# A change to a kernel

A Trainium2 kernel in raw Bass. Each change is traced through the code before it is run; then its result is given, and at the end why.

## The inputs

From the reference program:

~~~python
kernel_name = 'mk_seq_preln_d1_jaxref_r4_8b9ab8'
~~~

The reference program's inputs, by name, type and shape:

~~~text
L0_attn_x: float32 [2, 1024, 512]
L0_attn_Wq: float32 [512, 64]
L0_attn_Wk: float32 [512, 64]
L0_attn_Wv: float32 [512, 128]
L0_attn_Wo: float32 [128, 512]
L0_attn_Wb: float32 [512, 64]
L0_attn_bb: float32 [64]
L0_attn_Wd: float32 [512, 64]
L0_attn_bd: float32 [64]
L0_ffn_w1: float32 [1408, 512]
L0_ffn_w2: float32 [1408, 512]
L0_ffn_w3: float32 [512, 1408]
~~~

## The kernel

This version passes the check below. Parts that the changes do not touch are left out, as marked.

~~~python
import concourse.bass as bass
from concourse import mybir
from contextlib import ExitStack
class Steps:
    def __init__(self):
        self.n = 0
    def next(self):
        self.n += 1
        return self.n
def build_gated_delta_ternary_ffn(nc, x, Wq, Wk, Wv, Wo, Wb, bb, Wd, bd, w1, w2, w3, out):
    f32, f16, u32 = mybir.dt.float32, mybir.dt.float16, mybir.dt.uint32
    ALU, ACT, AX = mybir.AluOpType, mybir.ActivationFunctionType, mybir.AxisListType
    B, T, D = x.shape
    K, V, H = Wq.shape[1], Wv.shape[1], w1.shape[0]
    P = 128
    C = T // P
    DT, HT = D // P, H // P
    G = C // 2
    NL = 7
    FRONT = C
    QUICK = (0, 1, 3)
    GATED = 4
    LN_EPS, Q_EPS = 1e-5, 1e-8
    WN = HT * D
    QU = 4
    SL = WN // QU
    XS = 2048.0
    HS = 64.0
    ROUND = 1.5 * 2.0 ** 23
    QS = 3
# ... lines 31 to 36 left out
    with ctx:
        def sb(name, shape, dt=f32):
            return ctx.enter_context(nc.sbuf_tensor(name, shape, dt))
        def pb(name, dt=f32, n=512):
            return ctx.enter_context(nc.psum_tensor(name, [P, n], dt))
        def sem(name):
            return ctx.enter_context(nc.semaphore(name))
        x_sb = sb("x_sb", [P, B, C, D])
        XT = DT * 512
# ... lines 46 to 54 left out
        X = sb("X", [P, NL, 2 * P])
        tot = sb("tot", [P, 2, P])
        tmk = sb("tmk", [P, 2, 2 * 2 * P])
        xn = sb("xn", [P, 2, B, D])
        xn2 = sb("xn2", [P, B, D])
        xs = sb("xs", [P, B, 2, D], f16)
        xnT = sb("xnT", [P, 2, DT, B, P])
# ... lines 62 to 80 left out
        GT = sb("GT", [P, P])
        own = sb("own", [P, 2, P])
        S = sb("S", [P, V])
# ... lines 84 to 92 left out
            def __init__(self, flat):
                self.sp = flat[:, 0:2 * P].rearrange("p (a n) -> p a n", a=2)
                self.e_b, self.e_d, self.z_abs, self.z_pos, self.z_ln, self.u_1 = (
                    flat[:, n * P:(n + 1) * P] for n in range(2, 8))
# ... lines 97 to 100 left out
        bank = [pb(f"ffn{n}") for n in range(3)]
# ... lines 102 to 110 left out
        w_in = [[sem(f"w{n + 1}_load{h}") for h in range(2)] for n in range(3)]
        weights_in, wv_in, wo_in = sem("weights_in"), sem("wv_in"), sem("wo_in")
        bias_in = sem("bias_in")
        consts, filled, masks_made = sem("consts"), sem("filled"), sem("masks_made")
        resid_ready = sem("resid_ready")
        pool_steps, dve_steps, act_steps = sem("pool_steps"), sem("dve_steps"), sem("act_steps")
        stats_ready, rstd_ready = sem("stats_ready"), sem("rstd_ready")
        xn0_ready, xn1_ready = sem("xn0_ready"), sem("xn1_ready")
        steps_done = sem("steps_done")
        tile_T = sem("tile_T")
        xnT0_ready, xnT1_ready = sem("xnT0_ready"), sem("xnT1_ready")
        proj_done, v_done, v_stored = sem("proj_done"), sem("v_done"), sem("v_stored")
        z_copied, z_ready, beta_ready, u_ready = (sem("z_copied"), sem("z_ready"), sem("beta_ready"),
                                                  sem("u_ready"))
        stored = sem("stored")
        abs_done, abs_summed, sums_spread = sem("abs_done"), sem("abs_summed"), sem("sums_spread")
        ABS = (slice(0, 2), slice(2, 3))
        ABS_ACT, ABS_ACT_DONE = (3, 4, 2, 5, 6, 7, 8, 9), (6, 8)
        rounded12, rounded3 = sem("rounded12"), sem("rounded3")
        pool_rounded12, pool_rounded3 = sem("pool_rounded12"), sem("pool_rounded3")
        quantised12, quantised3 = sem("quantised12"), sem("quantised3")
        w12_in = [sem(f"w12_in{n}") for n in range(QS)]
        w3_in = [sem(f"w3_in{n}") for n in range(QS)]
        own_ready = sem("own_ready")
        factors_ready, chain_ready, levels_done = sem("factors_ready"), sem("chain_ready"), sem("levels_done")
        scores_ready, gt_ready, o_done = sem("scores_ready"), sem("gt_ready"), sem("o_done")
        state_ready, oT_ready, attn_done = sem("state_ready"), sem("oT_ready"), sem("attn_done")
        stats2_ready, rstd2_ready, xn2_ready = sem("stats2_ready"), sem("rstd2_ready"), sem("xn2_ready")
        xhi_ready, xlo0_ready, xlo1_ready, xT_in = (sem("xhi_ready"), sem("xlo0_ready"), sem("xlo1_ready"),
                                                    sem("xT_in"))
        gate_done, up_done = sem("gate_done"), sem("up_done")
        sig_ready, hid_ready, hi_ready, lo_ready = (sem("sig_ready"), sem("hid_ready"), sem("hi_ready"),
                                                    sem("lo_ready"))
        down_done, y_ready, y_stored = sem("down_done"), sem("y_ready"), sem("y_stored")
        def steady(c):
            return c - len([q for q in QUICK if q < c])
        def kept(c, a, b):
            return store[:, c, a * P:b * P]
        def FG(c, l):
            if l == 0:
                return kept(c, 1, 3)
            return X_odd[:, l - 1, :] if c == 1 else X[:, l - 1, :]
        def F(c, l):
            return FG(c, l)[:, 0:P]
        def Gk(c, l):
            return FG(c, l)[:, P:2 * P]
        def halves(c):
            return xs_odd if c % 2 else xs
        def query_beta(c):
            return store[:, c, :].rearrange("p (a n) -> p a n", n=P)[:, 0:4:3, :]
        def key_decay(c):
            return kept(c, 1, 3).rearrange("p (a n) -> p a n", a=2)
        def half(b):
            return slice(b * K, (b + 1) * K)
        def second(ap, l):
            return ap.rearrange("p (n two h) -> p n two h", two=2, h=2 ** l)[:, :, 1, :]
        def level(ap, l):
            return ap.rearrange("p (n h) -> p n h", h=2 ** l)
        off = [0]
        for l in range(NL):
            off.append(off[-1] + P // 2 ** (l + 1))
        def tot_of(c, l):
            return tot[:, c % 2, off[l - 1]:off[l]]
        def factors(c, l):
            n = P // 2 ** (l + 1)
            at = 2 * (2 * P - P // 2 ** l * 2)
            return tmk[:, c % 2, at:at + 4 * n]
        def scratch(c):
            return (scratch_front if c < GATED else scratch_late)[c % 2]
        def turned(c):
            return xnT[:, c % 2, :, :, :]
        def t_bank(c, b):
            return bank[b]
        def z_bank(c):
            return bank[2]
        def wo_bank(c, b):
            return bank[b] if c == 0 else pab[b]
        def sums_at(which):
            return (lev, pd)[which][:, ABS[which]]
        UNITS = HT + DT
        LAST = (G - 1, DT - 1)
        PE_AFTER = {"levels": (2, 7), "o": (4, 9), "wo": (5, 10)}
        DVE_AFTER = {"chain0": (0, 5), "chain1": (0, 5), "masks": (2, 7), "state": (4, 9),
                     "resid": (5, 11), "norm2": (5, 11), "apply": (6, 12), "xlo": (7, 12)}
        ACT_AFTER = {"gt": (2, 7), "oT": (4, 9), "xhi": (7, 12)}
        POOL_AFTER = {"fetch": (0, 3), "norm2": (6, 11), "xlo": (7, 12)}
        W12_FRONT = 3
        W12_AT = {0: (3, 4), 1: (5, 6), 2: (7, 8), 3: (9, 10)}
        W3_AT = {4: (0, 1), 5: (2, 3), 6: (4, 5), 7: (6, 7), 8: (8, 9), 9: (10,)}
        R12_AT = {0: (7,), 1: (8,)}
        R12_POOL, R3_POOL = (9, 10), (4, 5, 6, 7)
        R3_AT = {2: (0, 1), 3: (2, 3)}
        EXPS_AT = {(0, 11): (4, 5), (0, 13): (6,), (1, 12): (7,)}
        GATES_AT = {(0, 11): (4,), (0, 12): (5,), (0, 14): (6,), (1, 13): (7,)}
        R3_CUT = (0, 5 * P, H)
        def stages(after, u):
            return [(s, k) for s in after for k in range(2) if after[s][k] == u]
        def tile(c, b):
            return x_sb[:, b, c, :]
        def xT_tile(c, b):
            at = 2 * (c % 2) + b
            return xT[:, c // 2, :, :, at * P:(at + 1) * P].rearrange("p s t n -> p (s t) n")
        def tiles(ap):
            return ap.rearrange("p (t n) -> p t n", t=DT)
        carried = Steps()
        def carry_wait():
            n = carried.next()
            nc.vector.memset(idle[:, n - 1:n], 0.0)
        block = ctx.enter_context(nc.Block())
        @block.sync
        def _(sp_):
            def load_x(c):
                for b in range(B):
                    sp_.dma_start(x_sb[:, b, c, :], x_v[:, b, c, :]
                                  ).then_inc(xb_in[c][b], 16)
            def load_w(n, h):
                if n < 2:
                    at = slice(0, 6) if h == 0 else slice(6, HT)
                    sp_.dma_start(nat[n].rearrange("p (j c) -> p j c", j=HT)[:, at, :], wn_v[n][:, at, :]
                                  ).then_inc(w_in[n][h], 16)
                else:
                    at = slice(2 * h, 2 * h + 2)
                    sp_.dma_start(nat[2].rearrange("p (t r) -> p t r", t=DT)[:, at, :], w3_v[:, at, :]
                                  ).then_inc(w_in[n][h], 16)
            load_x(0)
            for dst, w in ((wqk[:, :, 0:K], Wq), (wqk[:, :, K:2 * K], Wk), (wbd[:, :, 0:K], Wb),
                           (wbd[:, :, K:2 * K], Wd)):
                sp_.dma_start(dst, w.rearrange("(t p) k -> p t k", p=P)).then_inc(weights_in, 16)
            load_x(1)
            load_x(2)
            sp_.dma_start(wv[:, :, :], Wv.rearrange("(t p) k -> p t k", p=P)).then_inc(wv_in, 16)
            load_x(3)
            load_w(0, 0)
            load_w(0, 1)
            load_x(4)
            load_w(1, 0)
            load_x(5)
            load_w(1, 1)
            sp_.dma_start(wo[:, :], Wo).then_inc(wo_in, 16)
            load_w(2, 0)
            load_w(2, 1)
            load_x(6)
            load_x(7)
            def turn_x(c):
                for b in range(B):
                    sp_.wait_ge((xlo0_ready, xlo1_ready)[b], c + 1)
                    sp_.dma_start_transpose(xT_tile(c, b), halves(c)[:, b, :, :].rearrange("p s n -> p (s n)")
                                            ).then_inc(xT_in, 16)
            def turn_w12(j):
                sp_.wait_ge(quantised12, j + 1)
                sp_.dma_start_transpose(w12T[:, :, j * P:(j + 1) * P],
                                        q12[:, j % QS, :, :].rearrange("p a n -> p (a n)")
                                        ).then_inc(w12_in[j % QS], 16)
            def turn_w3(j):
                sp_.wait_ge(quantised3, j + 1)
                if j == 0:
                    sp_.wait_ge(stored, GATED)
                sp_.dma_start_transpose(w3T[:, j, :].rearrange("p (t n) -> p t n", t=DT), q3[:, j % QS, :]
                                        ).then_inc(w3_in[j % QS], 16)
            def store_y(g, m):
                if (g, m) == LAST:
                    for h in range(2):
                        cols = slice(h * D // 2, (h + 1) * D // 2)
                        sp_.wait_ge(y_ready, 4 * g + m + 1 + h)
                        sp_.dma_start(out_v[:, m % 2, 2 * g + m // 2, cols],
                                      x_sb[:, m % 2, 2 * g + m // 2, cols]).then_inc(y_stored, 16)
                    return
                sp_.wait_ge(y_ready, 4 * g + m + 1)
                sp_.dma_start(out_v[:, m % 2, 2 * g + m // 2, :],
                              x_sb[:, m % 2, 2 * g + m // 2, :]).then_inc(y_stored, 16)
            turn_x(0)
            turn_w12(0)
            turn_x(1)
            for j in range(1, W12_FRONT):
                turn_w12(j)
            for g in range(G):
                for u in range(UNITS):
                    if g == 0:
                        for j in W12_AT.get(u, ()):
                            turn_w12(j)
                        for j in W3_AT.get(u, ()):
                            turn_w3(j)
                    if g < G - 1:
                        for s, k in stages(DVE_AFTER, u):
                            if s == "xlo":
                                turn_x(2 * g + 2 + k)
                    if u >= HT:
                        store_y(g, u - HT)
            sp_.wait_ge(y_stored, 16 * (4 * G + 1))
        @block.gpsimd
        def _(pool):
            st = Steps()
            def link(ins):
                ins.then_inc(pool_steps, 1)
                pool.wait_ge(pool_steps, st.next())
# ... lines 306 to 322 left out
            def rstd(c, n, mv, rs, scale, after=None):
                var = mv[:, c, :, 1]
                link(nc.gpsimd.tensor_tensor(ve[:, n, :], var, rconst[:, 0, :], ALU.add))
                link(nc.gpsimd.tensor_tensor(rs0[:, n, :], ve[:, n, :], rconst[:, 1, :], ALU.pow))
                link(nc.gpsimd.tensor_tensor(rs1[:, n, 0, :], rs0[:, n, :], rs0[:, n, :], ALU.mult))
                link(nc.gpsimd.tensor_tensor(rs1[:, n, 1, :], rs1[:, n, 0, :], ve[:, n, :], ALU.mult))
                link(nc.gpsimd.tensor_scalar(rs1[:, n, 0, :], rs1[:, n, 1, :], -0.5 * scale, 1.5 * scale,
                                             ALU.mult, ALU.add))
                return nc.gpsimd.tensor_tensor(rs[:, c, :], rs1[:, n, 0, :], rs0[:, n, :], ALU.mult)
            def norm(c):
                pool.wait_ge(stats_ready, steady(c) + 1)
                link(rstd(c, c, mv, rs, 1.0))
                nc.gpsimd.tensor_scalar(shift[:, c:c + 1], mv[:, c, 0, 0:1], rs[:, c, 0:1], -1.0,
                                        ALU.mult, ALU.mult).then_inc(rstd_ready, 1)
# ... lines 337 to 350 left out
            def fetch(c):
# ... lines 352 to 354 left out
                for l in range(NL):
                    t = (kept(c, 3, 4) if l == 0 else tot_of(c, l)).rearrange("p (n two) -> p n two", two=2)
                    m = factors(c, l).rearrange("p (a n two) -> p a n two", a=2, two=2)
                    prod = nc.gpsimd.tensor_tensor(tot_of(c, l + 1), t[:, :, 0], t[:, :, 1], ALU.mult)
# ... lines 359 to 366 left out
            def round12(j):
                for n in range(2):
                    at = nat[n][:, j * D:(j + 1) * D]
                    done = nc.gpsimd.tensor_scalar(at, at, inv[:, n:n + 1], ROUND, ALU.mult, ALU.add)
                done.then_inc(pool_rounded12, 1)
            def round3(k):
                t, h = k % DT, k // DT
                at = nat[2][:, t * H + R3_CUT[h]:t * H + R3_CUT[h + 1]]
                nc.gpsimd.tensor_scalar(at, at, inv[:, 2:3], ROUND, ALU.mult, ALU.add).then_inc(pool_rounded3, 1)
            def norm2(c):
                pool.wait_ge(stats2_ready, c + 1)
                rstd(c, C + c, mv2, rs2, XS).then_inc(rstd2_ready, 1)
            def attn(s, c):
                if s == "fetch":
                    fetch(c)
                if s == "norm2":
                    norm2(c)
                if s == "xlo":
                    xlo(c)
            def xlo(c):
                if c > 1:
                    pool.wait_ge(xT_in, 16 * B * (c - 1))
                pool.wait_ge(xhi_ready, B * c + 1)
                nc.gpsimd.tensor_tensor(halves(c)[:, 0, 1, :], xn2[:, 0, :], halves(c)[:, 0, 0, :],
                                        ALU.subtract).then_inc(xlo0_ready, 1)
            make_masks(range(3, NL))
# ... lines 393 to 423 left out
                    gates(6)
                fetch(2 * g + 3)
                norm2(2 * g + 2)
                xlo(2 * g + 2)
                norm2(2 * g + 3)
                xlo(2 * g + 3)
                if g == 1:
                    gates(7)
        @block.scalar
        def _(act):
            st = Steps()
            def link(ins):
                ins.then_inc(act_steps, 1)
                act.wait_ge(act_steps, st.next())
            for b in range(B):
                nc.scalar.dma_start(bias[half(b), 0:1], bb.rearrange("(k o) -> k o", o=1)).then_inc(bias_in, 16)
                nc.scalar.dma_start(bias[half(b), 1:2], bd.rearrange("(k o) -> k o", o=1)).then_inc(bias_in, 16)
            nc.scalar.preload_act_table_set("natural_log_exp_and_others")
            def evacuate_T(c):
                act.wait_ge(tile_T, 2 * c + 1)
                if c > 1:
                    act.wait_ge(v_done, c - 1)
                nc.scalar.activation(turned(c)[:, :, 0, :], tiles(t_bank(c, 0)[:, :]), ACT.Copy
                                     ).then_inc(xnT0_ready, 1)
                if c == C - 1:
                    return
                act.wait_ge(tile_T, 2 * c + 2)
                nc.scalar.activation(turned(c)[:, :, 1, :], tiles(t_bank(c, 1)[:, :]), ACT.Copy
                                     ).then_inc(xnT1_ready, 1)
            def guess(c):
                for b in range(B):
                    root = rs0[:, c, b:b + 1]
                    act.wait_ge(var_ready, B * QUICK.index(c) + b + 1)
                    link(nc.scalar.activation(root, mv[:, c, b, 1:2], ACT.Ln, bias=rconst[:, 0, 0:1]))
                    nc.scalar.activation(root, root, ACT.Exp, scale=-0.5).then_inc(guess_ready, 1)
            def guess2(c):
                root = rs0[:, C + c, :]
                act.wait_ge(stats2_ready, c + 1)
                link(nc.scalar.activation(root, mv2[:, c, :, 1], ACT.Ln, bias=rconst[:, 0, 0:1]))
                nc.scalar.activation(root, root, ACT.Exp, scale=-0.5).then_inc(guess2_ready, 1)
            def vcopy(c):
                act.wait_ge(v_done, c + 1)
                nc.scalar.activation(kept(c, 4, 6), pd[:, 0:B * V], ACT.Copy).then_inc(v_stored, 1)
            def apply(c):
                act.wait_ge(rstd_ready, steady(c) + 1)
                if c > 1:
                    act.wait_ge(tile_T, 2 * c - 3)
                nc.scalar.activation(xn[:, c % 2, 0, :], tile(c, 0), ACT.Identity, scale=rs[:, c, 0:1],
                                     bias=shift[:, c:c + 1]).then_inc(xn0_ready, 1)
            def zcopy(c):
                act.wait_ge(proj_done, c + 1)
                z = z_bank(c)[:, :].rearrange("p (a b n) -> p a b n", a=2, b=B)
                for b in range(B):
                    nc.scalar.activation(query_beta(c)[half(b), :, :], z[0:K, :, b, :], ACT.Copy)
                    copied = nc.scalar.activation(key_decay(c)[half(b), :, :], z[K:2 * K, :, b, :], ACT.Copy)
                copied.then_inc(z_copied, 1)
            def exps(c):
                s = scratch(c)
                act.wait_ge(z_copied, c + 1)
                if c > 1:
                    act.wait_ge(stored, c - 1)
                nc.scalar.activation(s.z_abs, kept(c, 2, 3), ACT.Abs, bias=bias[:, 1:2])
                link(nc.scalar.activation(s.e_b, kept(c, 3, 4), ACT.Exp, scale=-1.0, bias=bias[:, 0:1]))
                link(nc.scalar.activation(s.e_d, s.z_abs, ACT.Exp, scale=-1.0))
                nc.scalar.activation(s.z_ln, s.e_d, ACT.Ln, bias=ones[:, 0:1]).then_inc(z_ready, 1)
            def absum(i):
                n, q = i // QU, i % QU
                act.wait_ge(w_in[n][q // 2], 16)
                k = ABS_ACT.index(i)
                if k > 1:
                    act.wait_ge(abs_done, k - 1)
                nc.scalar.activation(abs_out[k % 2], tiles(nat[n][:, q * SL:(q + 1) * SL]), ACT.Abs,
                                     accum_out=abs_part[:, n, q:q + 1]).then_inc(abs_done, 1)
            def sign12(j):
                if j in R12_POOL:
                    act.wait_ge(pool_rounded12, R12_POOL.index(j) + 1)
                else:
                    act.wait_ge(rounded12, j + 1)
                if j >= QS:
                    act.wait_ge(w12_in[j % QS], 16 * (j // QS))
                for n in range(2):
                    done = nc.scalar.activation(q12[:, j % QS, n, :], nat[n][:, j * D:(j + 1) * D], ACT.Sign,
                                                bias=unround[:, 0:1])
                done.then_inc(quantised12, 1)
            def sign3(j):
                if j < 5:
                    act.wait_ge(rounded3, DT)
                else:
                    act.wait_ge(pool_rounded3, DT)
                if j == 0:
                    act.wait_ge(xT_in, 16 * B * 2)
                if j >= QS:
                    act.wait_ge(w3_in[j % QS], 16 * (j // QS))
                nc.scalar.activation(tiles(q3[:, j % QS, :]),
                                     nat[2].rearrange("p (t r) -> p t r", t=DT)[:, :, j * P:(j + 1) * P], ACT.Sign,
                                     bias=unround[:, 0:1]).then_inc(quantised3, 1)
            def attn(s, c):
                if s == "gt" and c < C - 1:
                    act.wait_ge(levels_done, c + 1)
                    nc.scalar.activation(GT[:, :].rearrange("p (b n) -> p b n", b=B), gt_at, ACT.Copy).then_inc(gt_ready, 1)
                if s == "oT":
                    act.wait_ge(o_done, c + 1)
                    if c > 0:
                        act.wait_ge(attn_done, c)
                    nc.scalar.activation(oT[:, :, :], oc[:, :].rearrange("p (b n) -> p b n", b=B)[:, :, 0:P],
                                         ACT.Copy).then_inc(oT_ready, 1)
                if s == "xhi":
                    if c > 1:
                        act.wait_ge(xT_in, 16 * B * (c - 1))
                    if c == 1:
                        act.wait_ge(tile_T, 2 * 7)
                    if c == 3:
                        for n in range(QS):
                            act.wait_ge(w3_in[n], 16 * len(range(n, HT, QS)))
                    for b in range(B):
                        act.wait_ge(xn2_ready, B * c + b + 1)
                        nc.scalar.activation(halves(c)[:, b, 0, :], xn2[:, b, :], ACT.Copy).then_inc(xhi_ready, 1)
            act.wait_ge(filled, 1)
            act.wait_ge(consts, 1)
            guess(0)
            evacuate_T(0)
            guess(1)
            zcopy(0)
            evacuate_T(1)
            act.wait_ge(bias_in, 64)
            link(nc.scalar.activation(bias[:, 0:1], bias[:, 0:1], ACT.Copy, scale=-1.0))
            exps(0)
            apply(2)
            vcopy(0)
            guess(3)
            zcopy(1)
            evacuate_T(2)
            exps(1)
            vcopy(1)
            zcopy(2)
            evacuate_T(3)
            exps(2)
            vcopy(2)
            absum(3)
            attn("gt", 0)
            apply(4)
            absum(4)
            zcopy(3)
            attn("oT", 0)
            evacuate_T(4)
            exps(3)
            absum(2)
            attn("gt", 1)
            absum(5)
            vcopy(3)
            absum(6)
            apply(5)
            zcopy(4)
            attn("oT", 1)
            evacuate_T(5)
            absum(7)
            vcopy(4)
            absum(8)
            apply(6)
            zcopy(5)
            evacuate_T(6)
            attn("xhi", 0)
            vcopy(5)
            guess2(1)
            apply(7)
            sign12(0)
            zcopy(6)
            attn("xhi", 1)
            evacuate_T(7)
            sign12(1)
            vcopy(6)
            zcopy(7)
            vcopy(7)
            absum(9)
            sign12(2)
            def group(g):
                for u in range(UNITS):
                    if u < HT:
                        act.wait_ge(gate_done, g * HT + u + 1)
                        if g * HT + u > 1:
                            act.wait_ge(hid_ready, g * HT + u - 1)
                        nc.scalar.activation(sig[:, u % 2, :], bank[2 * u % 3][:, :], ACT.Sigmoid,
                                             scale=1.0 / XS).then_inc(sig_ready, 1)
                    if 1 <= u <= HT:
                        act.wait_ge(hid_ready, g * HT + u)
                        if u == 1 and g > 0:
                            act.wait_ge(down_done, g * DT)
                        nc.scalar.activation(hid[:, 0, u - 1, :], hid32[:, (u - 1) % 2, :],
                                             ACT.Copy).then_inc(hi_ready, 1)
                    if g < G - 1:
                        for s, k in stages(ACT_AFTER, u):
                            attn(s, 2 * g + 2 + k)
                    if g == 0:
                        for j in W12_AT.get(u, ()):
                            sign12(j)
                        for j in W3_AT.get(u, ()):
                            sign3(j)
                    if (g, u) in ((0, 11), (1, 12)):
# ... lines 622 to 627 left out
        def _(dve):
            st = Steps()
            def link(ins):
                ins.then_inc(dve_steps, 1)
                dve.wait_ge(dve_steps, st.next())
# ... lines 633 to 640 left out
                done.then_inc(out_sem, 1)
            def quick_norm2(c):
                dve.wait_ge(guess2_ready, 1)
                link(nc.vector.scalar_tensor_tensor(rs1[:, C + c, 0, :], mv2[:, c, :, 1], LN_EPS, rs0[:, C + c, :],
                                                    ALU.add, ALU.mult))
                link(nc.vector.scalar_tensor_tensor(rs1[:, C + c, 1, :], rs1[:, C + c, 0, :], -0.5 * XS,
                                                    rs0[:, C + c, :], ALU.mult, ALU.mult))
                nc.vector.scalar_tensor_tensor(rs2[:, c, :], rs1[:, C + c, 1, :], 1.5 * XS, rs0[:, C + c, :],
                                               ALU.add, ALU.mult).then_inc(rstd2_ready, 1)
            def quick_stats(c):
                for b in range(B):
                    dve.wait_ge(xb_in[c][b], 16)
                    carry_wait()
                    link(nc.vector.bn_stats(stats[:, c, b, :], tile(c, b)))
                    carry_wait()
                    nc.vector.bn_aggr(mv[:, c, b, :], stats[:, c, b, :]).then_inc(var_ready, 1)
            def quick_apply(c):
                for b in range(B):
                    guess, scaled, root = rs0[:, c, b:b + 1], rs1[:, c, 0, b:b + 1], rs1[:, c, 1, b:b + 1]
                    dve.wait_ge(guess_ready, B * QUICK.index(c) + b + 1)
                    link(nc.vector.scalar_tensor_tensor(scaled, mv[:, c, b, 1:2], LN_EPS, guess, ALU.add, ALU.mult))
                    link(nc.vector.scalar_tensor_tensor(root, scaled, -0.5, guess, ALU.mult, ALU.mult))
                    link(nc.vector.scalar_tensor_tensor(rs[:, c, b:b + 1], root, 1.5, guess, ALU.add, ALU.mult))
                    if c > 1:
                        dve.wait_ge(tile_T, 2 * c - 3 + b)
                    nc.vector.tensor_scalar(xn[:, c % 2, b, :], tile(c, b), mv[:, c, b, 0:1], rs[:, c, b:b + 1],
                                            ALU.subtract, ALU.mult).then_inc((xn0_ready, xn1_ready)[b], 1)
            def evacuate_second(c):
                dve.wait_ge(tile_T, 2 * c + 2)
                dve.wait_ge(v_done, c - 1)
                nc.vector.tensor_copy(turned(c)[:, :, 1, :], tiles(t_bank(c, 1)[:, :])).then_inc(xnT1_ready, 1)
            def mean_var(c):
                for b in range(B):
                    dve.wait_ge(xb_in[c][b], 16)
                statistics(c, stats, mv, stats_ready)
            def apply(c):
                dve.wait_ge(rstd_ready, steady(c) + 1)
                if c > 1:
                    dve.wait_ge(tile_T, 2 * c - 2)
                nc.vector.tensor_scalar(xn[:, c % 2, 1, :], tile(c, 1), mv[:, c, 1, 0:1], rs[:, c, 1:2],
                                        ALU.subtract, ALU.mult).then_inc(xn1_ready, 1)
            def gates(c):
                s = scratch(c)
                dve.wait_ge(z_ready, c + 1)
                nc.vector.tensor_scalar(s.u_1, s.e_d, 1.0, -1.0, ALU.add, ALU.add).then_inc(u_ready, 1)
                link(nc.vector.tensor_scalar(s.e_b, s.e_b, 1.0, None, ALU.add))
                nc.vector.reciprocal(kept(c, 3, 4), s.e_b).then_inc(beta_ready, 1)
            def absum(i):
                n, q = i // QU, i % QU
                dve.wait_ge(w_in[n][q // 2], 16)
                return nc.vector.tensor_reduce(abs_part[:, n, q:q + 1], nat[n][:, q * SL:(q + 1) * SL], AX.X,
                                               ALU.add, apply_absolute_value=True)
            def sum_up(which):
                dve.wait_ge(abs_done, ABS_ACT_DONE[which])
                nc.vector.tensor_reduce(abs_sum[:, ABS[which]], abs_part[:, ABS[which], :], AX.X,
                                        ALU.add).then_inc(abs_summed, 1)
            def steps(which):
                dve.wait_ge(sums_spread, which + 1)
                link(nc.vector.tensor_scalar(gamma[:, ABS[which]], sums_at(which), 1.0 / (H * D), Q_EPS,
                                             ALU.mult, ALU.add))
                nc.vector.reciprocal(inv[:, ABS[which]], gamma[:, ABS[which]]).then_inc(steps_done, 1)
                dve.wait_ge(steps_done, which + 1)
            def round12(j):
                for n in range(2):
                    at = nat[n][:, j * D:(j + 1) * D]
                    done = nc.vector.tensor_scalar(at, at, inv[:, n:n + 1], ROUND, ALU.mult, ALU.add)
                done.then_inc(rounded12, 1)
            def round3(k):
                t, h = k % DT, k // DT
                at = nat[2][:, t * H + R3_CUT[h]:t * H + R3_CUT[h + 1]]
                nc.vector.tensor_scalar(at, at, inv[:, 2:3], ROUND, ALU.mult, ALU.add).then_inc(rounded3, 1)
            def chain(c, levels):
                for l in levels:
# ... lines 714 to 718 left out
                    if l < NL - 1:
                        link(step)
                    else:
                        step.then_inc(chain_ready, 1)
            def attn(s, c):
                if s == "chain0":
                    dve.wait_ge(factors_ready, c + 1)
                    dve.wait_ge(stored, c + 1)
                    if c > 1:
                        dve.wait_ge(o_done, c)
                    chain(c, range(0, 4))
                if s == "chain1":
                    chain(c, range(4, NL))
                if s == "masks":
                    dve.wait_ge(levels_done, c + 1)
                    if c == 0:
                        dve.wait_ge(masks_made, 2)
                    else:
                        dve.wait_ge(o_done, c)
                    scores = lev[:, :].rearrange("p (b n) -> p b n", b=B)
                    for l in range(NL):
                        n, h = P // 2 ** (l + 1), 2 ** l
                        link(nc.vector.copy_predicated(
                            sc[:, :, :].rearrange("p b (n two h) -> p b n two h", two=2, h=h)[:, :, :, 1, :],
                            level(mask[:, l, :], l).unsqueeze(1).broadcast_to([P, B, n, h]).bitcast(u32),
                            scores[:, :, l * K:(l + 1) * K].rearrange("p b (n h) -> p b n h", h=h)))
                    if c < C - 1:
                        dve.wait_ge(gt_ready, c + 1)
                    nc.vector.copy_predicated(
                        sc[:, :, :], ident[:, :].unsqueeze(1).broadcast_to([P, B, P]).bitcast(u32),
                        own_at.broadcast_to([P, B, P])).then_inc(scores_ready, 1)
                if s == "state" and c < C - 1:
                    dve.wait_ge(o_done, c + 1)
                    for b in range(B):
                        if c == 0:
                            done = nc.vector.tensor_copy(S[half(b), :], upd_at[half(b), :])
                        else:
                            done = nc.vector.scalar_tensor_tensor(
                                S[half(b), :], S[half(b), :], tot_of(c, NL)[half(b), :], upd_at[half(b), :],
                                ALU.mult, ALU.add)
                    done.then_inc(state_ready, 1)
                if s == "resid":
                    dve.wait_ge(attn_done, c + 1)
                    for b in range(B):
                        done = nc.vector.tensor_tensor(tile(c, b), tile(c, b), wo_bank(c, b)[:, :], ALU.add)
                    done.then_inc(resid_ready, 1)
                if s == "norm2":
                    dve.wait_ge(resid_ready, c + 1)
                    statistics(c, stats2, mv2, stats2_ready)
                if s == "apply":
                    dve.wait_ge(rstd2_ready, c + 1)
                    if c > 0:
                        dve.wait_ge(xhi_ready, B * c)
                        dve.wait_ge(xlo0_ready, c)
                        dve.wait_ge(xlo1_ready, c)
                    for b in range(B):
                        nc.vector.tensor_scalar(xn2[:, b, :], tile(c, b), mv2[:, c, b, 0:1], rs2[:, c, b:b + 1],
                                                ALU.subtract, ALU.mult).then_inc(xn2_ready, 1)
                if s == "xlo":
                    if c > 1:
                        dve.wait_ge(xT_in, 16 * B * (c - 1))
                    dve.wait_ge(xhi_ready, B * c + 2)
                    nc.vector.tensor_tensor(halves(c)[:, 1, 1, :], xn2[:, 1, :], halves(c)[:, 1, 0, :],
                                            ALU.subtract).then_inc(xlo1_ready, 1)
            nc.vector.memset(unround[:, :], -ROUND)
            nc.vector.memset(sc[:, :, :], 0.0)
            nc.vector.memset(tmk[:, :, :], 1.0)
            nc.vector.memset(ones[:, :], 1.0).then_inc(filled, 1)
            quick_stats(0)
            quick_apply(0)
            quick_stats(1)
            quick_apply(1)
            mean_var(2)
            quick_stats(3)
            apply(2)
            gates(0)
            quick_apply(3)
            mean_var(4)
            gates(1)
            attn("chain0", 0)
            attn("chain1", 0)
            absum(0)
            attn("masks", 0)
            apply(4)
            attn("chain0", 1)
            attn("chain1", 1)
            attn("state", 0)
            mean_var(5)
            attn("masks", 1)
            attn("resid", 0)
            apply(5)
            attn("state", 1)
            mean_var(6)
            attn("norm2", 0)
            link(absum(1))
            apply(6)
            attn("resid", 1)
            sum_up(0)
# ... lines 817 to 833 left out
            round12(4)
            sum_up(1)
            round12(5)
            round12(6)
            gates(3)
            def group(g):
                for u in range(UNITS):
                    if u < HT:
                        dve.wait_ge(up_done, g * HT + u + 1)
                        dve.wait_ge(sig_ready, g * HT + u + 1)
                        if g * HT + u > 1:
                            dve.wait_ge(hi_ready, g * HT + u - 1)
                            dve.wait_ge(lo_ready, g * HT + u - 1)
                        nc.vector.scalar_tensor_tensor(hid32[:, u % 2, :], bank[(2 * u + 1) % 3][:, :],
                                                       HS / XS, sig[:, u % 2, :], ALU.mult,
                                                       ALU.mult).then_inc(hid_ready, 1)
                    if 1 <= u <= HT:
                        dve.wait_ge(hi_ready, g * HT + u)
                        nc.vector.tensor_tensor(hid[:, 1, u - 1, :], hid32[:, (u - 1) % 2, :],
                                                hid[:, 0, u - 1, :], ALU.subtract).then_inc(lo_ready, 1)
                    if u >= HT and g < G - 1:
                        for s, k in stages(DVE_AFTER, u):
                            attn(s, 2 * g + 2 + k)
                    if u >= HT:
                        m = u - HT
                        y = tile(2 * g + m // 2, m % 2)
                        for h in range(2 if (g, m) == LAST else 1):
                            cols = slice(h * D // 2, (h + 1) * D // 2) if (g, m) == LAST else slice(0, D)
                            dve.wait_ge(down_done, g * DT + m + 1 + h)
                            nc.vector.scalar_tensor_tensor(y[:, cols], bank[(2 * HT + m + h) % 3][:, cols], 1.0 / HS, y[:, cols], ALU.mult,
                                                           ALU.add).then_inc(y_ready, 1)
                    for c in GATES_AT.get((g, u), ()):
                        gates(c)
                    if u < HT and g < G - 1:
                        for s, k in stages(DVE_AFTER, u):
                            attn(s, 2 * g + 2 + k)
                    if g == 0:
                        for j in R12_AT.get(u, ()):
                            round12(j)
                        if u == 1:
                            steps(1)
                        for k in R3_AT.get(u, ()):
                            round3(k)
            for g in range(G):
                group(g)
        @block.tensor
        def _(pe):
            pe.wait_ge(consts, 1)
            def transposes(c, b):
                pe.wait_ge((xn0_ready, xn1_ready)[b], c + 1)
                if c > 0:
                    pe.wait_ge((xnT0_ready, xnT1_ready)[b], c)
                for t in range(DT):
                    done = nc.tensor.transpose(t_bank(c, b)[:, t * P:(t + 1) * P], xn[:, c % 2, b, t * P:(t + 1) * P],
                                               ident[:, :])
                done.then_inc(tile_T, 1)
            def project_z(c):
                pe.wait_ge(xnT0_ready, c + 1)
                pe.wait_ge(xnT1_ready, c + 1)
                if c > 0:
                    pe.wait_ge(z_copied, c)
                for a, w in enumerate((wqk, wbd)):
                    for t in range(DT):
                        done = nc.tensor.matmul(z_bank(c)[:, a * 256:(a + 1) * 256], w[:, t, :],
                                                turned(c)[:, t, :, :], start=t == 0, stop=t == DT - 1)
                done.then_inc(proj_done, 1)
            def project_v(c, batches=range(B)):
                if c > 0:
                    pe.wait_ge(v_stored, c)
                for b in batches:
                    for t in range(DT):
                        done = nc.tensor.matmul(pd[:, b * V:(b + 1) * V], turned(c)[:, t, b, :], wv[:, t, :],
                                                start=t == 0, stop=t == DT - 1)
                if b == B - 1:
                    done.then_inc(v_done, 1)
            def spread(which):
                pe.wait_ge(abs_summed, which + 1)
                pe.wait_ge((resid_ready, v_stored)[which], (2, FRONT)[which])
                nc.tensor.matmul(sums_at(which), ones[:, :], abs_sum[:, ABS[which]], start=True, stop=True
                                 ).then_inc(sums_spread, 1)
            def attn(s, c):
                if s == "levels":
                    pe.wait_ge(chain_ready, c + 1)
                    if c > 0:
                        pe.wait_ge(state_ready, c)
                        pe.wait_ge(oT_ready, c)
                        if c > 1:
                            pe.wait_ge(resid_ready, c)
                    for l in range(NL - 1):
                        for a in range(2):
                            for b in range(B):
                                nc.tensor.matmul(pab[b][half(a), l * K + a * K // 2:l * K + (a + 1) * K // 2],
                                                 Gk(c, l)[half(b), half(a)],
                                                 second(F(c, l)[half(b), half(a)], l), start=True, stop=True)
                    for b in range(B):
                        nc.tensor.matmul(pab[b][half(0), (NL - 1) * K:NL * K], Gk(c, NL - 1)[half(b), half(0)],
                                         second(F(c, NL - 1)[half(b), :], NL - 1), start=True, stop=True)
                    pe.wait_ge(own_ready, c + 1)
                    for a in range(2):
                        for b in range(B):
                            done = nc.tensor.matmul(pco[b][half(a), 2 * P:2 * P + 1], own[half(b), c % 2, half(a)],
                                                    ones[half(b), 0:1], start=True, stop=True)
                    if c < C - 1:
                        for a in range(2):
                            for b in range(B):
                                done = nc.tensor.matmul(gt_at[half(a), b, :], Gk(c, NL)[half(b), half(a)],
                                                        ident[half(b), half(b)], start=True, stop=True)
                    done.then_inc(levels_done, 1)
                if s == "o":
                    pe.wait_ge(scores_ready, c + 1)
                    if c > 0:
                        pe.wait_ge(state_ready, c)
                        for a in range(2):
                            for b in range(B):
                                nc.tensor.matmul(pco[b][half(a), 0:P], S[half(b), half(a)], F(c, NL)[half(b), :],
                                                 start=True, stop=False)
                    for b in range(B):
                        for a in range(2):
                            done = nc.tensor.matmul(pco[b][half(a), 0:P], kept(c, 4 + b, 5 + b)[:, half(a)],
                                                    sc[:, b, :], start=c == 0, stop=True)
                    if c < C - 1:
                        pe.wait_ge(gt_ready, c + 1)
                        for b in range(B):
                            done = nc.tensor.matmul(upd_at[half(b), :], GT[:, half(b)], kept(c, 4 + b, 5 + b),
                                                    start=True, stop=True)
                    done.then_inc(o_done, 1)
                if s == "wo":
                    pe.wait_ge(oT_ready, c + 1)
                    if c > 0:
                        pe.wait_ge(state_ready, min(c + 1, C - 1))
                    else:
                        pe.wait_ge(xnT0_ready, 5)
                        pe.wait_ge(xnT1_ready, 5)
                    for b in range(B):
                        done = nc.tensor.matmul(wo_bank(c, b)[:, :], oT[:, b, :], wo[:, :], start=True, stop=True)
                    done.then_inc(attn_done, 1)
            def turn(c):
                for b in range(B):
                    transposes(c, b)
            def keep_warm(count):
                for n in range(count):
                    at = n % 4 * 2 * P
                    nc.tensor.matmul(lev[:, at:at + 2 * P], ident16[:, 0:P], ident16[:, 0:2 * P], start=True, stop=True)
# ... lines 977 to 1016 left out
            def bank_free(g, n):
                m = n - 3
                if m < 0:
                    if n < 2 and g > 0:
                        pe.wait_ge(y_ready, g * DT - 1 + n)
                    return
                if m < 2 * HT:
                    pe.wait_ge(hid_ready if m % 2 else sig_ready, g * HT + m // 2 + 1)
                else:
                    pe.wait_ge(y_ready, g * DT + m - 2 * HT + 1)
            def group(g):
                pe.wait_ge(xT_in, 64 * g + 64)
                for u in range(UNITS):
                    if u < HT:
                        if g == 0:
                            pe.wait_ge(w12_in[u % QS], 16 * (u // QS + 1))
                        for a in range(2):
                            n = 2 * u + a
                            bank_free(g, n)
                            if g == 0 and n == 2:
                                pe.wait_ge(z_copied, FRONT)
                            for t in range(DT):
                                for part in range(2):
                                    done = nc.tensor.matmul(
                                        bank[n % 3][:, :], w12T[:, a * DT + t, u * P:(u + 1) * P],
                                        xT[:, g, part, t, :],
                                        start=t == 0 and part == 0, stop=t == DT - 1 and part == 1)
                            done.then_inc((gate_done, up_done)[a], 1)
                    else:
                        m = u - HT
                        bank_free(g, 2 * HT + m)
                        for h in range(2 if (g, m) == LAST else 1):
                            cols = slice(h * D // 2, (h + 1) * D // 2) if (g, m) == LAST else slice(0, D)
                            if h == 1:
                                bank_free(g, 2 * HT + m + 1)
                            for part in range(2):
                                for j in range(HT):
                                    if m == 0:
                                        pe.wait_ge((hi_ready, lo_ready)[part], g * HT + j + 1)
                                        if g == 0 and part == 0:
                                            pe.wait_ge(w3_in[j % QS], 16 * (j // QS + 1))
                                    done = nc.tensor.matmul(bank[(2 * HT + m + h) % 3][:, cols],
                                                            hid[:, part, j, m * P:(m + 1) * P], w3T[:, j, cols],
                                                            start=part == 0 and j == 0,
                                                            stop=part == 1 and j == HT - 1)
                            done.then_inc(down_done, 1)
                    if g < G - 1:
                        for s, k in stages(PE_AFTER, u):
                            attn(s, 2 * g + 2 + k)
                    if g == 0 and u == 0:
                        spread(1)
            for g in range(G):
                group(g)
_INS = ['L0_attn_x', 'L0_attn_Wq', 'L0_attn_Wk', 'L0_attn_Wv', 'L0_attn_Wo', 'L0_attn_Wb', 'L0_attn_bb',
        'L0_attn_Wd', 'L0_attn_bd', 'L0_ffn_w1', 'L0_ffn_w2', 'L0_ffn_w3']
def kernel(**inputs):
    import numpy as _np
    import concourse.bacc as _bacc
    from concourse import mybir as _mybir
    from concourse.bass_utils import run_bass_kernel_spmd as _run
# ... lines 1077 to 1079 left out
    for name in _INS:
        a = _np.ascontiguousarray(inputs[name])
        arrays[f"in_{name}_dram"] = a
        args.append(nc.dram_tensor(f"in_{name}_dram", a.shape, _mybir.dt.from_np(a.dtype),
                                   kind="ExternalInput").ap())
    x = inputs['L0_attn_x']
    out = nc.dram_tensor("out_0_dram", x.shape, _mybir.dt.float32, kind="ExternalOutput").ap()
# ... lines 1087 to 1090 left out
~~~

## The check

Each version is built for the chip and then run in the instruction-level simulator with its race detector on. The run must end, and the outputs must be finite and agree with the reference within bounds. A version can fail by a data race, a semaphore race, a deadlock, NaN or inf, wrong values, a read of memory that it has not written, or a refusal by the build. The simulator fills memory that was never written with NaN and refuses most reads of bytes that still belong to an earlier tile.

## Change 1, to the kernel above

~~~diff
--- before.py
+++ after.py
@@ -135,6 +135,7 @@
         factors_ready, chain_ready, levels_done = sem("factors_ready"), sem("chain_ready"), sem("levels_done")
         scores_ready, gt_ready, o_done = sem("scores_ready"), sem("gt_ready"), sem("o_done")
         state_ready, oT_ready, attn_done = sem("state_ready"), sem("oT_ready"), sem("attn_done")
+        xnT_part = sem("xnT_part")
         stats2_ready, rstd2_ready, xn2_ready = sem("stats2_ready"), sem("rstd2_ready"), sem("xn2_ready")
         xhi_ready, xlo0_ready, xlo1_ready, xT_in = (sem("xhi_ready"), sem("xlo0_ready"), sem("xlo1_ready"),
                                                     sem("xT_in"))
@@ -189,6 +190,7 @@
             return (lev, pd)[which][:, ABS[which]]
         UNITS = HT + DT
         LAST = (G - 1, DT - 1)
+        CUT = (slice(0, D - P), slice(D - P, D))
         PE_AFTER = {"levels": (2, 7), "o": (4, 9), "wo": (5, 10)}
         DVE_AFTER = {"chain0": (0, 5), "chain1": (0, 5), "masks": (2, 7), "state": (4, 9),
                      "resid": (5, 11), "norm2": (5, 11), "apply": (6, 12), "xlo": (7, 12)}
@@ -196,7 +198,7 @@
         POOL_AFTER = {"fetch": (0, 3), "norm2": (6, 11), "xlo": (7, 12)}
         W12_FRONT = 3
         W12_AT = {0: (3, 4), 1: (5, 6), 2: (7, 8), 3: (9, 10)}
-        W3_AT = {4: (0, 1), 5: (2, 3), 6: (4, 5), 7: (6, 7), 8: (8, 9), 9: (10,)}
+        W3_AT = {4: (0, 1), 5: (2, 3), 6: (4,), 7: (5, 6), 8: (7, 8), 9: (9, 10)}
         R12_AT = {0: (7,), 1: (8,)}
         R12_POOL, R3_POOL = (9, 10), (4, 5, 6, 7)
         R3_AT = {2: (0, 1), 3: (2, 3)}
@@ -241,8 +243,8 @@
             sp_.dma_start(wv[:, :, :], Wv.rearrange("(t p) k -> p t k", p=P)).then_inc(wv_in, 16)
             load_x(3)
             load_w(0, 0)
+            load_x(4)
             load_w(0, 1)
-            load_x(4)
             load_w(1, 0)
             load_x(5)
             load_w(1, 1)
@@ -270,7 +272,7 @@
             def store_y(g, m):
                 if (g, m) == LAST:
                     for h in range(2):
-                        cols = slice(h * D // 2, (h + 1) * D // 2)
+                        cols = CUT[h]
                         sp_.wait_ge(y_ready, 4 * g + m + 1 + h)
                         sp_.dma_start(out_v[:, m % 2, 2 * g + m // 2, cols],
                                       x_sb[:, m % 2, 2 * g + m // 2, cols]).then_inc(y_stored, 16)
@@ -448,7 +450,8 @@
                 if c == C - 1:
                     return
                 act.wait_ge(tile_T, 2 * c + 2)
-                nc.scalar.activation(turned(c)[:, :, 1, :], tiles(t_bank(c, 1)[:, :]), ACT.Copy
+                n = DT // 2 if c == 0 else DT
+                nc.scalar.activation(turned(c)[:, 0:n, 1, :], tiles(t_bank(c, 1)[:, :])[:, 0:n, :], ACT.Copy
                                      ).then_inc(xnT1_ready, 1)
             def guess(c):
                 for b in range(B):
@@ -536,8 +539,12 @@
                         for n in range(QS):
                             act.wait_ge(w3_in[n], 16 * len(range(n, HT, QS)))
                     for b in range(B):
-                        act.wait_ge(xn2_ready, B * c + b + 1)
-                        nc.scalar.activation(halves(c)[:, b, 0, :], xn2[:, b, :], ACT.Copy).then_inc(xhi_ready, 1)
+                        xhi(c, b)
+                        if (c, b) == (1, 0):
+                            evacuate_T(C - 1)
+            def xhi(c, b):
+                act.wait_ge(xn2_ready, B * c + b + 1)
+                nc.scalar.activation(halves(c)[:, b, 0, :], xn2[:, b, :], ACT.Copy).then_inc(xhi_ready, 1)
             act.wait_ge(filled, 1)
             act.wait_ge(consts, 1)
             guess(0)
@@ -589,7 +596,6 @@
             sign12(0)
             zcopy(6)
             attn("xhi", 1)
-            evacuate_T(7)
             sign12(1)
             vcopy(6)
             zcopy(7)
@@ -665,6 +671,10 @@
                         dve.wait_ge(tile_T, 2 * c - 3 + b)
                     nc.vector.tensor_scalar(xn[:, c % 2, b, :], tile(c, b), mv[:, c, b, 0:1], rs[:, c, b:b + 1],
                                             ALU.subtract, ALU.mult).then_inc((xn0_ready, xn1_ready)[b], 1)
+            def evacuate_part():
+                dve.wait_ge(tile_T, 2)
+                nc.vector.tensor_copy(turned(0)[:, DT // 2:DT, 1, :], tiles(t_bank(0, 1)[:, :])[:, DT // 2:DT, :]
+                                      ).then_inc(xnT_part, 1)
             def evacuate_second(c):
                 dve.wait_ge(tile_T, 2 * c + 2)
                 dve.wait_ge(v_done, c - 1)
@@ -786,6 +796,7 @@
             nc.vector.memset(ones[:, :], 1.0).then_inc(filled, 1)
             quick_stats(0)
             quick_apply(0)
+            evacuate_part()
             quick_stats(1)
             quick_apply(1)
             mean_var(2)
@@ -858,7 +869,7 @@
                         m = u - HT
                         y = tile(2 * g + m // 2, m % 2)
                         for h in range(2 if (g, m) == LAST else 1):
-                            cols = slice(h * D // 2, (h + 1) * D // 2) if (g, m) == LAST else slice(0, D)
+                            cols = CUT[h] if (g, m) == LAST else slice(0, D)
                             dve.wait_ge(down_done, g * DT + m + 1 + h)
                             nc.vector.scalar_tensor_tensor(y[:, cols], bank[(2 * HT + m + h) % 3][:, cols], 1.0 / HS, y[:, cols], ALU.mult,
                                                            ALU.add).then_inc(y_ready, 1)
@@ -890,7 +901,9 @@
             def project_z(c):
                 pe.wait_ge(xnT0_ready, c + 1)
                 pe.wait_ge(xnT1_ready, c + 1)
-                if c > 0:
+                if c == 0:
+                    pe.wait_ge(xnT_part, 1)
+                else:
                     pe.wait_ge(z_copied, c)
                 for a, w in enumerate((wqk, wbd)):
                     for t in range(DT):
@@ -1046,7 +1059,7 @@
                         m = u - HT
                         bank_free(g, 2 * HT + m)
                         for h in range(2 if (g, m) == LAST else 1):
-                            cols = slice(h * D // 2, (h + 1) * D // 2) if (g, m) == LAST else slice(0, D)
+                            cols = CUT[h] if (g, m) == LAST else slice(0, D)
                             if h == 1:
                                 bank_free(g, 2 * HT + m + 1)
                             for part in range(2):
~~~

### Trace

1. The diff, hunk by hunk.
 - New semaphore `xnT_part`.
 - New `CUT`, column slices 0:384 and 384:512 (`xT_tile` uses 512-wide tiles, so D=512 and DT=4).
 - `W3_AT`: when w3 column blocks 4 to 10 are signed (ACT) and turned (SP).
 - Load order on SP: `load_x(4)` moves ahead of `load_w(0, 1)`.
 - `store_y`: `CUT` for the last tile.
 - `evacuate_T(0)`, batch 1: ACT copies only tiles 0:2 out of `bank[1]`.
 - ACT `xhi` becomes a helper, and `evacuate_T(C - 1)` runs between xhi(1,0) and xhi(1,1). The later `evacuate_T(7)` is removed.
 - DVE gains `evacuate_part`: tiles 2:4 of `bank[1]` into `turned(0)[:, 2:4, 1, :]`, incrementing `xnT_part`.
 - That call sits after `quick_apply(0)`.
 - DVE `group` uses `CUT`.
 - `project_z(0)` on PE waits `xnT_part` 1.
 - PE `group` uses `CUT`.

2. `CUT`. For (g, m) = (3, 3), PE writes `bank[(2 * HT + m + h) % 3][:, cols]`, with HT=11: banks 25%3=1 and 26%3=2. DVE reads the same bank with the same `cols` after `down_done` g * DT + m + 1 + h, and SP stores the same `cols` after `y_ready` 4 * g + m + 1 + h. The two slices cover 0:512 once, and the count of increments is still two. PE writes bank 2 while DVE reads bank 1, so those two stay apart. All three users were changed together; this closes.

3. `W3_AT`. Does the list still name 0 to 10 once, in order? 0,1 / 2,3 / 4 / 5,6 / 7,8 / 9,10: yes, over u=4..9. Both ACT and SP read the same table. `sign3(4)` waits `rounded3` 4, and `sign3(5)` waits `pool_rounded3` 4, now at u=7 rather than u=6. `sign3(6)` waits `w3_in[0]` 32, met by turns 0 and 3. At u=7 ACT runs xhi(2), then sign3(5), sign3(6); SP runs turn_w3(5), turn_w3(6), then turn_x(2). No turn waits on something behind it. PE needs w3_in at u=11, and `xhi(3)` needs all of them at u=12; turn 10 is at u=9. Closed.

4. Load order. `xb_in[4][b]` and `w_in[0][1]` are separate semaphores, each waited for by its own name. A swap of two issues with different destinations and separate semaphores breaks no count.

5. `evacuate_T(7)` inside `xhi(1)`. Could ACT wait for something only xhi(1,1) allows? It waits `tile_T` 15 and `v_done` 6. `transposes(7, 0)` needs `xn0_ready` 8 (ACT `apply(7)`, earlier in the list) and `xnT0_ready` 7 (`evacuate_T(6)`, earlier). `v_done` 6 is already met, because `vcopy(5)` waited for it. xhi(1,1) feeds `xlo1_ready`, `turn_x(1)` and `xT_in` 64, which PE awaits at group(0). The PE and DVE front schedules are partly left out, so the exact place of transposes(7) is not visible; no printed wait closes a cycle. `def xhi` is bound before `attn("xhi", 0)` is called. The write of `turned(7)[:, :, 0, :]` keeps its `v_done` guard. Batch 1 of tile 7 is left to DVE as before, by the `return`.

6. The split of tile 0, batch 1: coverage first. ACT writes `turned(0)[:, 0:2, 1, :]`, DVE writes `[:, 2:4, 1, :]`; together they are all four tiles. `project_z(0)` waits `xnT1_ready` 1 and `xnT_part` 1, so its reads are ordered. `project_v(0)` stands behind project_z(0)'s data through the same PE waits, if the hidden order keeps it later, as `vcopy(0)` after `zcopy(0)` suggests.

7. Does `transposes(1, 1)` overwrite `bank[1]` before DVE has read its half? It waits `xnT1_ready` 1, now only ACT's half. It also waits `xn1_ready` 2, raised by DVE in `quick_apply(1)`, which is issued after `evacuate_part`. The Trainium skill gives VectorE a strict FIFO, and a `link` wait in quick_stats(1) and several in quick_apply(1) lie between. That path orders the overwrite.

8. Can `evacuate_part` hang DVE? It waits `tile_T` 2, which needs transposes(0,1), which needs `xn1_ready` 1 from `quick_apply(0)` just before it. The printed waits let it through.

9. Now the two readers against each other. ACT: `act.wait_ge(tile_T, 2 * c + 2)`, for c=0 that is 2, then a read of `bank[1]` columns 0:256. DVE: `dve.wait_ge(tile_T, 2)`, then a read of `bank[1]` columns 256:512. `t_bank(c, b)` returns `bank[b]`, one [P, 512] fp32 tensor of 2048 bytes per partition: a single PSUM bank, all four quadrants. Is there any edge between the two? ACT's instruction increments `xnT1_ready`, which DVE does not await; DVE's increments `xnT_part`, which only PE awaits. Neither waits for the other.

10. Does disjointness of columns help? No: by the Trainium skill's PSUM page, ScalarE and VectorE touching the same bank and quadrant together collide, read against read included, disjoint columns included, with wrong data returned. Both wake on the same `tile_T` increment unless ACT is still in the batch 0 copy, and each read lasts some hundreds of cycles, so overlap is likely as well as allowed.

11. Compared with neighbouring code: `masks` makes DVE wait `gt_ready` before reading `own_at`, after ACT's read of `gt_at`, though neither writes there. `evacuate_second` on DVE takes `bank[1]` whole while ACT takes `bank[0]`. Sigmoid and the up product read different banks, 2u%3 and (2u+1)%3. Nowhere printed do ACT and DVE visibly share one bank unordered; the new pair does.

12. Weighing. Loads, `W3_AT`, `CUT` and the moved evacuation hold up on the printed lines. The bytes written are complete and ordered for PE. The one fault is the unordered pair of reads of `bank[1]` at the first tile, early in the run, before any output. The forecast is a PSUM bank conflict between ACT and DVE; the remaining doubt is whether the detector treats two reads as one.

Verdict before the run: it fails with a data race (chance of passing: 12 in 100).

### Result

The version failed with a data race.

~~~text
PsumBankConflict: PSUM bank conflict (core 0): Activation READ(ffn1) and the earlier DVE READ(ffn1) both use PSUM bank 1, partitions 0-31, and nothing orders them: the earlier instruction is DVE instruction #21 and engine Activation is only synchronized with DVE instructions through #20.
Prior Instruction I-1407 : DVE TensorCopy wait:S[tile_T]>=2 out=[dt.float32@xnT_set+640:[[2048, 128], [256, 2], [1, 128]]] in=[dt.float32@ffn1_set+256:[[512, 128], [1, 256]]]  update:S[xnT_part]++1
Current Instruction I-787 : ACT Activation wait:S[tile_T]>=2 out=[dt.float32@xnT_set+128:[[2048, 128], [256, 2], [1, 128]]] in=[dt.float32@ffn1_set:[[512, 128], [1, 256]], 0, 1, 0] func=ActivationFunctionType.Copy  update:S[xnT1_ready]++1
~~~

## Trying a fix

Steps 9 and 10 found this fault: `I-1407` (DVE, `ffn1_set+256`) and `I-787` (Activation, `ffn1_set`) each wait only for `tile_T` 2 and read PSUM bank 1. One must await the other; ACT waiting for `xnT_part` keeps the split and lets DVE read during ACT's batch 0 copy.

~~~diff
--- before.py
+++ after.py
@@ -451,4 +451,6 @@
                     return
                 act.wait_ge(tile_T, 2 * c + 2)
+                if c == 0:
+                    act.wait_ge(xnT_part, 1)
                 n = DT // 2 if c == 0 else DT
                 nc.scalar.activation(turned(c)[:, 0:n, 1, :], tiles(t_bank(c, 1)[:, :])[:, 0:n, :], ACT.Copy
~~~

`xnT_part` reaches 1 only when DVE's copy completes, so ACT's read of `bank[1]` follows it. DVE needs `tile_T` 2, hence `xn1_ready` 1 and `guess(0)`, which ACT issues before this wait, so no printed cycle appears. The semaphore has one increment, so its count cannot race. `transposes(1, 1)` gains another ordered path. The remaining doubt is the moved `evacuate_T(C - 1)`, whose PE neighbours are left out. Chance of passing: 88 in 100.

The patched version passed the check.

The run confirms that ordering ACT's read behind `xnT_part` removes the conflict and leaves no second fault that the check finds; the patched version was not run on a chip. The patch cures the fault: the bank has one reader at a time. It keeps the split and gives up only the two halves being read at once, which is not allowed here because both halves cover the same quadrants of one bank. The printed lines show no other place to mend.

## Why change 1 failed

The message reports two engines that read one bank and quadrant with nothing to order them. By the Trainium skill's PSUM page, two engines' accesses to one bank and quadrant collide when they come at once, reads against reads included. Before the change one ACT instruction read the whole of `bank[1]` for this tile, so there was no second reader.

A chip could be harmed too: when such reads overlap, the page reports `PSUM_COLLISION`, status 1004 and mostly wrong data. Whether these two overlap in time on a chip was not run.

The trace in hindsight. The forecast was right. Step 9 decided it, and step 10 supplied the rule. The result settles the doubt left in step 12: the detector does treat two reads of one bank as a conflict. The patched version keeps the load order, `W3_AT`, `CUT` and the moved `evacuate_T(C - 1)`, and also the split, which agrees with steps 2 to 8, though no run tested any of these alone. Step 6 (order of `project_v(0)`), step 5 (place of `transposes(7)`) and step 11 (where `gt_at` and `own_at` lie) rested partly on left-out lines. Step 1 gives a false reason for D=512: `xT_tile` slices 128 columns, `at * P:(at + 1) * P`, and does not show D. The sizes themselves are right: in the message `xnT` has a row of 2048 elements, which is 2 * DT * B * P with B * P = 256, so DT=4.

To carry over. When a change splits the evacuation of one PSUM tensor between ScalarE and VectorE, work out the bank and quadrants of each half. Where the halves share a bank and quadrant, look for a wait, or a chain of waits, that orders one instruction after the other; a shared wait on the producer is not one, and disjoint columns or two reads do not excuse its absence.
